# A change to a kernel

A Trainium2 kernel in raw Bass for eight cores. Each change is traced through the code before it is run; then its result is given, and at the end why.

## The inputs

From the reference program:

~~~python
kernel_name = 'mk_decoder_postln_d2_seqx_r8_70b428'
~~~

The reference program's inputs, by name, type and shape, before any split over the cores:

~~~text
x: float32 [8, 256, 128]
ctx_1024: float32 [8, 512, 128]
L0_attn_Wq: float32 [128, 128]
L0_attn_bq: float32 [128]
L0_attn_Wk: float32 [128, 128]
L0_attn_bk: float32 [128]
L0_attn_Wv: float32 [128, 128]
L0_attn_bv: float32 [128]
L0_attn_Wo: float32 [128, 128]
L0_attn_norm_w: float32 [8]
L0_xattn_Wq: float32 [128, 128]
L0_xattn_bq: float32 [128]
L0_xattn_Wk: float32 [128, 128]
L0_xattn_bk: float32 [128]
L0_xattn_Wv: float32 [128, 128]
L0_xattn_bv: float32 [128]
L0_xattn_Wo: float32 [128, 128]
L0_xattn_bo: float32 [128]
L0_ffn_w1: float32 [512, 128]
L0_ffn_conv_w: float32 [512, 1, 3]
L0_ffn_conv_b: float32 [512]
L0_ffn_w2: float32 [128, 512]
L1_attn_wq: float32 [128, 128]
L1_attn_wk: float32 [128, 128]
L1_attn_wv: float32 [128, 128]
L1_attn_wgq: float32 [128, 64]
L1_attn_wgk: float32 [128, 64]
L1_attn_wgv: float32 [128, 64]
L1_attn_r_out_w: float32 [64, 128]
L1_attn_gate_local_w: float32 [16, 8]
L1_attn_gate_remote_w: float32 [16, 8]
L1_attn_w_out: float32 [128, 128]
L1_xattn_ln_g: float32 [128]
L1_xattn_ln_b: float32 [128]
L1_xattn_cln_g: float32 [128]
L1_xattn_cln_b: float32 [128]
L1_xattn_Wq: float32 [128, 1024]
L1_xattn_Wkv: float32 [128, 128]
L1_xattn_Wo: float32 [1024, 128]
L1_xattn_Wff1: float32 [128, 1024]
L1_xattn_Wff2: float32 [512, 128]
L1_ffn_up: float32 [8, 256, 128]
L1_ffn_gate: float32 [8, 256, 128]
L1_ffn_down: float32 [8, 128, 256]
L1_ffn_router: float32 [8, 128]
L1_ffn_w_up_s: float32 [256, 128]
L1_ffn_w_gate_s: float32 [256, 128]
L1_ffn_w_down_s: float32 [128, 256]
~~~

## The kernel

This version passes the check below. Parts that the changes do not touch are left out, as marked.

~~~python
from contextlib import ExitStack
import numpy as np
import concourse.bass as bass
from concourse import mybir
F32 = mybir.dt.float32
F16 = mybir.dt.float16
BF16 = mybir.dt.bfloat16
ALU = mybir.AluOpType
ACT = mybir.ActivationFunctionType
AX = mybir.AxisListType
NCORES, S, D, SC = 8, 256, 128, 512
P = 128
NT = S // P
NK = SC // P
NH, DH = 16, 8
NG, HG = 4, 4
ROWS = P // HG
ONE_ROW = 3 * DH
HID = 512
NLH, NL = 8, 64
LCH = S // NL
WIN = 32
XH, XD = 16, 64
# ... lines 24 to 33 left out
UNITS = (NG, 2 * NG)
LAYER = sum(UNITS)
LATENT_BANK = (7, 0)
RING = 6
LAG = (3, 3, 3, 2, 3, 5)
LOW_LAG = (1, 2, 2, 0, 2, 2)
PER_GROUP = (1, 2)
# ... lines 41 to 55 stand in the diff
    (2, 1, 5): 2, (2, 1, 6): 1, (2, 1, 7): 2, (2, 1, 8): 10, (2, 1, 9): 8, (2, 1, 10): 4, ('ffn', 2): 27, 'hidden': 1,
    ('window', 0): 43, ('window', 4): 11, ('to_wide', 0): 8, ('to_wide', 1): 4, ('to_wide', 2): 34, 'norm': 34,
}
AT_00 = (0, 2, 3)
AT_01 = (2, 2, 5, 5, 6, 6, 7, 1, 1, 2, 3, 4, 8, 8, 10)
AT_10 = (0, 1, 3, 4, 5, 5, 6, 6)
AT_11 = (0, 3, 4, 9, 0, 1, 3, 9)
AT_20 = (0, 1, 1, 2, 4, 5)
AT_21 = (0, 1, 4, 4, 4, 5, 8, 8, 12)
def units_before(L, t):
    return LAYER * L + UNITS[0] * t
def groups_before(L, t):
    return NG * (NT * (L - 1) + t)
def tile(t):
    return slice(t * P, t * P + P)
# ... lines 71 to 91 left out
def decoder_program(nc, x, ctx, w, w12, rows, convrows, cst, out):
    with ExitStack() as st:
        def sb(name, shape, dt=F32):
            return st.enter_context(nc.sbuf_tensor(name, shape, dt))
# ... lines 96 to 99 left out
        sig = Signals()
# ... lines 101 to 125 left out
        wsum = sb("wsum", [P, 2])
        wcl = sb("wcl", [P, 4])
        ident = sb("ident", [P, P])
        ident16 = sb("ident16", [P, P], F16)
        identb = sb("identb", [P, P], BF16)
        ones = sb("ones", [P, P])
# ... lines 132 to 138 left out
        def weight(name):
            a, b = W_AT[name]
            return W[:, a:b]
# ... lines 142 to 144 left out
        def const(name):
            a, b = C_AT[name]
            return CST[:, a:b]
# ... lines 148 to 156 left out
        Z = sb("Z", [P, NT, D])
        XT = sb("XT", [P, S])
        ZT = sb("ZT", [P, S])
        XNT = sb("XNT", [P, S])
        CTXT = sb("CTXT", [P, S])
        CNT = sb("CNT", [P, SC])
# ... lines 163 to 169 left out
        QE = view(1, 2048, [NT, NH, ROWS], F16)
        KE = view(1, 2560, [NT, NH, ROWS], F16)
        Q0 = view(1, 3072, [NG, S], F16)
        K0 = view(1, 3584, [NG, S], F16)
        QT = sb("QT", [P, NG, S], F16)
        HL = sb("HL", [P, 2, 2, S], F16)
        SEL = sb("SEL", [P, 2, 2, NG * P], F16)
# ... lines 177 to 183 stand in the diff
        U = view(2, 2 * 1024, [NT, HID])
        HQ = sb("HQ", [P, NT, HID], BF16)
        HT = sb("HT", [P, NT, HID], BF16)
        XP = sb("XP", [P, 2 * NL])
        GQT = sb("GQT", [64, S])
        GKBD = sb("GKBD", [64, NLH * NL])
# ... lines 190 to 217 left out
        PS = st.enter_context(nc.psum_tensor("PS", [P, 8, 512], F32))
        def bank(k, lo=0, n=512):
            return PS[:, k, lo:lo + n]
        def sm(a, n):
            return SM[:, a:a + n]
        STATS, MV, VAR, VAR2, RSTD, RSTD2 = 0, 36, 48, 54, 486, 492
        SSUM, RMS2, QMAX = 64, 128, 416
# ... lines 225 to 236 left out
        def _(sp):
# ... lines 238 to 240 left out
            def load_rows(n):
                a, b = R_AT[R_LOADS[n][0][0]][0], R_AT[R_LOADS[n][-1][0]][1]
                sp.dma_start(R[:, a:b], rows[:, a:b].to_broadcast([P, b - a])).then_inc(sig[f"rows_in{n}"], 16)
# ... lines 244 to 251 left out
            sp.dma_start(CONV.rearrange("p k n -> p (k n)"), convrows.to_broadcast([P, 3 * HID])).then_inc(sig["conv_in"], 16)
# ... lines 253 to 257 left out
            sp.wait_ge(sig["stored"], 16 * NT)
        @block.tensor
# ... lines 260 to 265 stand in the diff
                for t in range(NT):
                    pe.wait_ge(sig[ready], counts[t])
                    ins = tr(bank(k, t * P, P), src[:, t, :], ident[:])
                ins.then_inc(sig[name], 1)
            def transpose_tile(src, t, name, ready, n):
                pe.wait_ge(sig[ready], n)
                tr(bank(t, 0, P), src[:, t, :], ident[:]).then_inc(sig[name], 1)
# ... lines 273 to 301 left out
            def shift_rows(L, t, g):
# ... lines 303 to 310 left out
                tr(bank(t).bitcast(F16)[:, 0:P], NMP[:, t, g, :], ident16[:]).then_inc(sig["nmT_ps"], 1)
            def scores(L, t, i):
                n, g, kt, nq = unit(L, t, i)
                if L:
                    pe.wait_ge(sig["qs"], groups_before(L, t) + g + 1)
                else:
                    pe.wait_ge(sig["k4_0"], t + 1)
                    pe.wait_ge(sig["qkT"], 2 * t + 2)
# ... lines 319 to 325 left out
                if masked:
                    a = 0 if kt == t else P
                    ins = mm(bank(4 + n % 2, 0, HG * nq), identb[:],
                             masks[:, L - 1, KEY_QUERY, a:a + nq].unsqueeze(1).to_broadcast([P, HG, nq]), start=False, stop=True)
                ins.then_inc(sig["st_ps"], 1)
                scored[0] = n + 1
            def weigh(L, t, i):
                n, g, kt, nq = unit(L, t, i)
                pe.wait_ge(sig["plo_pool" if on_pool(L, t, i) else "plo"], LOW_COUNT[L, t, i])
                if i == 0:
# ... lines 336 to 344 stand in the diff
                    for part in (0, 1):
                        w_ = halves(PN[:, n % RING, :], part)[:, j * nq:j * nq + nq]
                        mm(o, w_, v[:, 0, kt, h, 0:ncol], start=(i, j, part) == (0, 0, 0), stop=False, skip_group_check=True)
# ... lines 348 to 353 stand in the diff
                if g < NG:
                    shift_rows(L, t, g)
            def lead(L, t):
                return [lambda: maxima(L, t, 0), lambda: ahead(L, t, 0)]
            def attention(L, t, side=(), at=()):
                for i in range(UNITS[t] + LAG[2 * L + t]):
                    keep_warm((L, t, i))
                    if i < UNITS[t]:
                        if L and i % PER_GROUP[t] == 0:
# ... lines 363 to 377 stand in the diff
            def queries1(t):
                pe.wait_ge(sig["xT"], 2 + t + 1)
                mm(bank(t, P, P), weight("q1"), XT[:, tile(t)], start=True, stop=True).then_inc(sig["qc_ps"], 1)
            def query_stack(t):
                pe.wait_ge(sig["qc"], t + 1)
                stack(6 + t, QUERIES, t).then_inc(sig["q_ps"], 1)
            def maxima(L, t, g):
# ... lines 385 to 391 stand in the diff
            def hidden_bias(t):
                pe.wait_ge(sig["max"], LAYER)
                mm(bank(2 + t), ones[0:1, :], row("cb")[0:1, :], start=True, stop=False)
# ... lines 395 to 402 left out
            pe.wait_ge(sig["ident"], 1)
# ... lines 404 to 406 left out
            for t in range(NT):
                keep_warm(("qkv", t))
                pe.wait_ge(sig["xT"], t + 1)
                mm(bank(2 + t, 0, 384), XT[:, tile(t)], weight("qkv0"), start=True, stop=True).then_inc(sig["qkv_ps"], 1)
            transpose_tiles(CTX, 6, "cT_ps", "ctx_in", (16, 16))
            def stacks(t):
                keep_warm(("stacks", t))
                pe.wait_ge(sig["ident"], 2)
                pe.wait_ge(sig["qe" if t == 0 else "qe_pool"], 1)
                for n, e in enumerate((QE, KE)):
                    for g in range(NG):
                        ins = tr(bank(t).bitcast(F16)[:, (n * NG + g) * P:(n * NG + g) * P + P], e[:, t, HG * g:HG * g + HG, :], ident16[:])
                ins.then_inc(sig["qkT_ps"], 1)
            def keys1():
# ... lines 421 to 427 stand in the diff
                pe.wait_ge(sig["sel"], 1)
                stack(2 + t, KEYS_, t).then_inc(sig["k_ps"], 1)
            def values1():
# ... lines 431 to 444 stand in the diff
                keep_warm(("ffn", n))
# ... lines 446 to 453 left out
                hidden_tap(1, k)
# ... lines 455 to 467 stand in the diff
                for c in range(FFC):
                    ins = tr(bank(4 + t).bitcast(BF16)[:, c * P:c * P + P], HQ[:, t, c * P:c * P + P], identb[:])
# ... lines 470 to 476 left out
            def queries_keys2(t):
# ... lines 478 to 480 left out
                mm(bank(t, 2 * P, P), weight("k2"), XT[:, tile(t)], start=True, stop=True).then_inc(sig["qc_ps"], 1)
# ... lines 482 to 486 left out
            def values2(t):
                pe.wait_ge(sig["wg"], 1)
                pe.wait_ge(sig["q"], 2 + t + 1)
                mm(bank(t, 0, P), XT[:, tile(t)], weight("v2"), start=True, stop=True)
                mm(bank(t, P, 2 * NH), XT[:, tile(t)], WG[:], start=True, stop=True).then_inc(sig["v2_ps"], 1)
            def latent_stacks():
                pe.wait_ge(sig["xp"], 1)
                pe.wait_ge(sig["v2"], 2)
# ... lines 495 to 501 stand in the diff
                if t == 0:
                    pe.wait_ge(sig["k4_2"], 2)
                else:
                    pe.wait_ge(sig["qs"], groups_before(2, 0) + NG)
# ... lines 506 to 517 left out
            def latent_back(t):
                pe.wait_ge(sig["rem"], t + 1)
                tr(PS[0:64, LATENT_BANK[t], 0:P], REM[:, t, :], ident[:]).then_inc(sig["remT_ps"], 1)
            def latent_out(t):
                pe.wait_ge(sig["remT"], t + 1)
                mm(bank(LATENT_BANK[t], 0, P), REMT[:, tile(t)], weight("rout")[0:64, :], start=True, stop=True).then_inc(sig["rem2_ps"], 1)
# ... lines 524 to 654 left out
            for t in range(NT):
                ins = mm(bank(7, t * P, P), FF[:, 3, t * P:t * P + P], weight("ff2")[:, 3 * P:4 * P], start=False, stop=t == NT - 1,
                         skip_group_check=True)
# ... lines 658 to 660 left out
            transpose_tiles(X, 0, "xT_ps", "x5", (1, 2))
            pe.wait_ge(sig["xT"], 7)
# ... lines 663 to 672 stand in the diff
                for t in range(NT):
                    ins = mm(bank(4 + e // 2, (e % 2) * S + t * P, P), OHB[:, t, e:e + 1].to_broadcast([P, P]), identb[:], start=True, stop=True)
                if e % 2:
                    ins.then_inc(sig["mb_ps"], 1)
            for i in range(2):
                for part, c in enumerate((i, 2 + i)):
# ... lines 679 to 700 left out
        def _(act):
            f = nc.scalar.activation
            did = Steps("act_step")
            def nothing():
                pass
            def copy_xT(n, t=None):
                act.wait_ge(sig["xT_ps"], n)
                if t is None:
                    f(XT[:], bank(0, 0, S), ACT.Copy).then_inc(*did("xT"))
# ... lines 710 to 716 stand in the diff
                func, scale, bias = (ACT.Exp, float(DH) ** -0.5, LN_LIFT[:]) if L else (ACT.Square, LIFT / DH, 0.0)
                act.wait_ge(sig["st_ps"], n + 1)
                if n >= RING:
                    act.wait_ge(sig["pv_ps"], n - RING + 1)
                f(PN[:, n % RING, 0:HG * nq], bank(4 + n % 2, 0, HG * nq), func, scale=scale, bias=bias).then_inc(*did("p"))
            def attention(L, t, side=(), at=()):
                for i in range(UNITS[t] + LAG[2 * L + t]):
                    if i < UNITS[t]:
                        weights(L, t, i)
                    for step in [s for s, a in zip(side, at) if a == i]:
                        step()
            def high_queries1(t):
                act.wait_ge(sig["qc_ps"], t + 1)
                f(HL[:, 0, QUERIES, tile(t)], bank(t, P, P), ACT.Identity, bias=column(5)).then_inc(*did("qc_hi"))
            def copy_queries(k, n, t):
# ... lines 732 to 738 stand in the diff
                f(XST[:, 1 + t * P:1 + t * P + P], bank(t, 0, P), ACT.Copy).then_inc(*did("xsT"))
            def to_ffn(t):
                return [lambda: copy_zT(1, t), nothing, lambda: copy_xsT(t)]
# ... lines 742 to 745 left out
            def high_queries(t):
                act.wait_ge(sig["roped" if t == 0 else "roped_pool"], 1)
                for n, (e, parts) in enumerate(((KE, slice(0, 2)), (QE, slice(0, 3, 2)))):
                    f(e[:, t].rearrange("p h (a e) -> p h a e", e=DH)[:, :, parts, :],
                      QR[:, t, (1 - n) * D:(2 - n) * D].rearrange("p (h e) -> p h e", e=DH).unsqueeze(2).to_broadcast([P, NH, 2, DH]),
                      ACT.Copy).then_inc(*did("qkhi"))
# ... lines 752 to 754 left out
            def stacks(t):
                act.wait_ge(sig["qkT_ps"], t + 1)
                for n, dst in ((1, K0), (0, Q0)):
# ... lines 758 to 764 stand in the diff
                f(KS[:, :, tile(t)], bank(2 + t).rearrange("p (g n) -> p g n", g=NG), ACT.Identity, bias=const("one")).then_inc(*did("ks"))
# ... lines 766 to 771 stand in the diff
            stacks(0)
# ... lines 773 to 779 stand in the diff
                step()
# ... lines 781 to 789 stand in the diff
                act.wait_ge(sig["hT_ps"], t + 1)
                f(HT[:, t, :], bank(4 + t).bitcast(BF16)[:, 0:512], ACT.Copy).then_inc(*did("hT"))
            def high_parts2(t):
                act.wait_ge(sig["qc_ps"], 2 + t + 1)
                f(HL[:, 0, :, tile(t)], bank(t, P, 2 * P).rearrange("p (a n) -> p a n", a=2), ACT.Copy).then_inc(*did("qc_hi"))
            def gates2(t):
                act.wait_ge(sig["v2"], t + 1)
                f(GATE[:, t], bank(t, P, 2 * NH), ACT.Tanh, scale=0.5).then_inc(*did("gate"))
# ... lines 798 to 800 left out
            def latent_copy(t):
                act.wait_ge(sig["lpT_ps"], t + 1)
                f(LPT[:, t], bank(LATENT_BANK[t]), ACT.Copy).then_inc(*did("lpT"))
            def latent_back(t):
                act.wait_ge(sig["remT_ps"], t + 1)
                f(REMT[:, tile(t)], PS[0:64, LATENT_BANK[t], 0:P], ACT.Copy).then_inc(*did("remT"))
            def latent_out(t):
                act.wait_ge(sig["rem2_ps"], t + 1)
                f(REMO[:, t], bank(LATENT_BANK[t], 0, P), ACT.Copy).then_inc(*did("remo"))
# ... lines 810 to 839 left out
            def wide_row(c):
                act.wait_ge(sig["row_ps"], c + 1)
                f(QX[0:1, c, :], PS[0:1, 6, :], ACT.Copy).then_inc(*did("row"))
            def wide_exp(c, kt):
                act.wait_ge(sig["sx_ps"], NK * c + kt + 1)
                if c >= 2 and kt == 0:
                    act.wait_ge(sig["pvx_ps"], c - 1)
                f(PX[:, c % 2, kt, :], bank(3 + (NK * c + kt) % 2), ACT.Exp, scale=float(XD) ** -0.5, bias=LN_LIFT[:]).then_inc(*did("px"))
            def wide_oT(c):
                act.wait_ge(sig["oT_ps"], c + 1)
                f(OT[:, c, :], bank(6, 0, S), ACT.Copy).then_inc(*did("oT"))
# ... lines 851 to 855 left out
            for c in range(NP + 2):
                for kt in range(NK):
# ... lines 858 to 862 left out
                    if c < NP:
                        wide_exp(c, kt)
                if 2 <= c:
                    wide_oT(c - 2)
# ... lines 867 to 873 stand in the diff
                f(THM[:, i, :], bank(i, S, S), ACT.Tanh, scale=0.5).then_inc(*did("thm"))
        @block.gpsimd
        def _(pool):
            g_ = nc.gpsimd
            did = Steps("pool_step")
            def settle():
                pool.wait_ge(*did.latest())
            for m in (ident, identb, ident16):
                g_.memset(m[:], 0.0).then_inc(*did())
            g_.memset(LN_LIFT[:], float(np.log(LIFT))).then_inc(*did("lift_set"))
            pool.wait_ge(sig["pool_step"], 3)
            for m, name in ((ident, "ident"), (identb, "pool_set"), (ident16, "ident")):
                g_.affine_select(out=m[:], in_=m[:], compare_op=ALU.not_equal, fill=1.0, base=0, pattern=[[-1, P]],
# ... lines 887 to 894 stand in the diff
                    g_.tensor_tensor(sm(RSTD2 + b, width), sm(VAR2 + b, width), powm[:, 0:width], ALU.pow).then_inc(*did("rstd2"))
                g_.tensor_tensor(sm(RSTD + b, width), sm(VAR + b, width), powm[:, 0:width], ALU.pow).then_inc(*did("rstd"))
            def low_parts(L, t, i):
# ... lines 898 to 908 stand in the diff
                    if i < UNITS[t] and on_pool(L, t, i):
                        low_parts(L, t, i)
                    for step in [s for s, a in zip(side, at) if a == i]:
                        step()
            def nothing():
# ... lines 914 to 916 left out
            g_.memset(masks[:], 0.0).then_inc(*did())
            g_.memset(NMP[:], 0.0).then_inc(*did())
            settle()
            shapes = ((KEY_QUERY, 256, 1, 0), (QUERY_KEY0, 128, -1, 0), (QUERY_KEY1, 256, -1, P))
            for l in range(2):
                for k, n, sign, base in shapes:
                    m = masks[:, l, k, 0:n]
                    g_.affine_select(out=m, in_=m, compare_op=ALU.is_ge, fill=NEG, base=base,
                                     pattern=[[sign, n]], channel_multiplier=-sign).then_inc(*did())
            settle()
            for k, n, sign, base in shapes:
                m = masks[:, 1, k, 0:n]
                g_.affine_select(out=m, in_=m, compare_op=ALU.is_ge, fill=NEG, base=WIN - 1 - base,
                                 pattern=[[-sign, n]], channel_multiplier=sign).then_inc(*did("pool_set" if k == QUERY_KEY1 else None))
            g_.memset(VBD[:], 0.0).then_inc(*did())
            g_.memset(maskl[:], 0.0).then_inc(*did())
            g_.memset(V65[:], 1.0).then_inc(*did())
# ... lines 934 to 1004 left out
        def _(dve):
            v = nc.vector
            did = Steps("dve_step")
            def settle():
                dve.wait_ge(*did.latest())
            def norm_stats(src, tiles, block=0, again=False):
# ... lines 1011 to 1021 left out
                v.tensor_scalar(sm(VAR + b, n), var, EPS, None, ALU.add).then_inc(*did("var"))
                return did.count["var"]
            def norm_apply(dst, src, tiles, n, name, root=None):
                dve.wait_ge(sig["rstd" if root is None else "rstd2"], n)
                for t in tiles:
                    v.tensor_scalar(dst[:, t, :], src[:, t, :], sm(MV + 2 * t, 1), sm((RSTD if root is None else root) + t, 1), ALU.subtract, ALU.mult).then_inc(*did(name))
# ... lines 1028 to 1042 left out
            def head_stacks(L, t, src):
                for j in range(HG):
                    v.tensor_scalar(K4[L % 2][:, j, :, tile(t)], src[:, :, tile(t)], const("head")[:, j:j + 1], None, ALU.mult).then_inc(
                        *did(f"k4_{L}" if j == HG - 1 else None))
# ... lines 1047 to 1057 stand in the diff
                    maxima(L, t, g + 1)
                if g < NG:
                    shift(L, t, g)
            def lead(L, t):
                return [lambda: maxima(L, t, 0), lambda: ahead(L, t, 0)]
            def attention(L, t, side=(), at=()):
                for i in range(UNITS[t] + LAG[2 * L + t]):
                    if L and i < UNITS[t] and i % PER_GROUP[t] == 0:
                        ahead(L, t, i // PER_GROUP[t] + 1)
                    n = i - LOW_LAG[2 * L + t]
                    if 0 <= n < UNITS[t] and not on_pool(L, t, n):
                        low_parts(L, t, n)
                    for step in [s for s, a in zip(side, at) if a == i]:
                        step()
# ... lines 1072 to 1083 left out
            def weighed(L, t):
                dve.wait_ge(sig["pv_ps"], units_before(L, t) + UNITS[t])
                return bank(6 + t, 0, NH * 9).rearrange("p (h e) -> p h e", e=9), Z[:, t, :].rearrange("p (h e) -> p h e", e=DH)
            def nothing():
# ... lines 1088 to 1119 left out
            def rotated():
# ... lines 1121 to 1132 left out
                v.tensor_tensor(KE[:, 0, :, 16:24], kk, KE[:, 0, :, 0:8], ALU.subtract).then_inc(*did())
                dve.wait_ge(sig["qkhi"], 2)
                v.tensor_tensor(QE[:, 0, :, 8:16], qq, QE[:, 0, :, 0:8], ALU.subtract).then_inc(*did("qe"))
            def first_stacks(t):
                dve.wait_ge(sig["qkT"], 2 * t + 1)
                head_stacks(0, t, K0)
            def squared_norms():
                dve.wait_ge(sig["sq"], NT)
                v.tensor_reduce(sm(SSUM, 64), SQ[:].rearrange("p t (a e) -> p (t a) e", e=DH), AX.X, ALU.add).then_inc(*did())
                v.tensor_tensor(sm(QMAX, 64), sm(QMAX, 64), sm(QMAX, 64), ALU.mult).then_inc(*did())
                settle()
                v.tensor_scalar(sm(SSUM, 64), sm(SSUM, 64), 1.0 / DH, RMS_EPS, ALU.mult, ALU.add).then_inc(*did())
                settle()
                v.reciprocal(sm(SSUM, 64), sm(SSUM, 64)).then_inc(*did())
                settle()
# ... lines 1148 to 1168 stand in the diff
            def last_values():
                dve.wait_ge(sig["v1_hi"], 1)
                v.tensor_tensor(v9[1][1], V1.rearrange("p t (h e) -> p t h e", h=NH), v9[1][0], ALU.subtract).then_inc(*did("v1"))
            def weight_sums():
                dve.wait_ge(sig["w12_in"], 16)
                for n in range(2):
# ... lines 1175 to 1188 stand in the diff
                                       op0=ALU.add, op1=ALU.subtract).then_inc(*did("qc"))
            def to_second(t):
                return [lambda: first_out(t), lambda: residual(0, t), lambda: norm_apply(X, Y, (t,), norms[0, t], "x1"),
                        lambda: low_queries1(t), nothing]
            def second_stacks():
                dve.wait_ge(sig["ks"], 2)
                for j in range(HG):
                    v.tensor_scalar(K4[1][:, j], KS[:], const("head")[:, j:j + 1], None, ALU.mult).then_inc(*did("k4_1" if j == HG - 1 else None))
# ... lines 1197 to 1206 left out
            def second_out(t):
                src, z = weighed(1, t)
                v.reciprocal(sm(REC + 16 * t, 16), src[:, :, DH]).then_inc(*did())
                settle()
                v.tensor_tensor(z, src[:, :, 0:DH], sm(REC + 16 * t, 16).unsqueeze(2).to_broadcast([P, NH, DH]), ALU.mult).then_inc(*did("z"))
# ... lines 1212 to 1241 left out
            for t in range(NK):
                b = CTX_BLOCK + t
                v.tensor_scalar(CN[:, t, :], CTX[:, t, :], sm(MV + 2 * b, 1), sm(RSTD + b, 1), ALU.subtract, ALU.mult).then_inc(
                    *did("cn" if t == NK - 1 else None))
            for t in range(NT):
# ... lines 1247 to 1249 left out
                v.tensor_reduce(sm(AMAX + t, 1), U[:, t, :], AX.X, ALU.max, apply_absolute_value=True).then_inc(*did())
# ... lines 1251 to 1253 left out
                v.tensor_scalar(U[:, t, :], U[:, t, :], sm(SCALE + t, 1), ROUND, ALU.mult, ALU.add).then_inc(*did())
                settle()
                v.tensor_scalar(HQ[:, t, :], U[:, t, :], -ROUND, None, ALU.add).then_inc(*did("hq"))
            def wide_keys():
                dve.wait_ge(sig["khi"], 1)
# ... lines 1259 to 1265 stand in the diff
                v.tensor_tensor(V65[:, 1, :, 0:XD], vps, V65[:, 0, :, 0:XD], ALU.subtract).then_inc(*did("xkv"))
            wide_keys()
            for t in range(NT):
                dve.wait_ge(sig["f_ps"], t + 1)
                v.scalar_tensor_tensor(out=Y[:, t, :], in0=bank(t, 0, P), scalar=sm(DESCALE + t, 1), in1=X[:, t, :],
# ... lines 1271 to 1277 left out
            def chunk_sums(t):
                dve.wait_ge(sig["xT"], 4 + t + 1)
                a = slice(t * NL // 2, (t + 1) * NL // 2)
                v.tensor_reduce(XP[:, a], XT[:, tile(t)].rearrange("p (n a) -> p n a", a=LCH), AX.X, ALU.add).then_inc(*did())
                if t:
                    settle()
                    v.tensor_copy(XP[:, NL:2 * NL], XP[:, 0:NL]).then_inc(*did("xp"))
            def low_parts2(t):
                dve.wait_ge(sig["qc_hi"], 2 + t + 1)
                v.tensor_tensor(HL[:, 1, :, tile(t)], bank(t, P, 2 * P).rearrange("p (a n) -> p a n", a=2), HL[:, 0, :, tile(t)],
                                ALU.subtract).then_inc(*did("qc"))
            def keys2(t):
                dve.wait_ge(sig["k_ps"], 2 + t + 1)
                v.tensor_scalar(KS[:, :, tile(t)], bank(6 + t).rearrange("p (g n) -> p g n", g=NG), const("one"), None, ALU.add).then_inc(*did())
                settle()
                head_stacks(2, t, KS)
            def values2(t):
                dve.wait_ge(sig["v2_ps"], t + 1)
                ps = bank(t, 0, P).rearrange("p (h e) -> p h e", e=DH)
                v.tensor_copy(v9[2][0][:, t], ps).then_inc(*did())
# ... lines 1298 to 1304 stand in the diff
                    vals = PS[r, 1, S + NL:S + 2 * NL].rearrange("p (c b e) -> p c b e", c=4, b=2)[:, :, a, :]
                    v.tensor_scalar(VBD[r, :, 9 * a:9 * a + 8], vals, 1.0 / LCH, None, ALU.mult).then_inc(*did())
                v.tensor_tensor(GKBD[:].rearrange("p (h n) -> p h n", h=NLH), PS[0:64, 1, S:S + NL].unsqueeze(1).to_broadcast([64, NLH, NL]),
                                const("latm")[0:64, :].unsqueeze(2).to_broadcast([64, NLH, NL]), ALU.mult).then_inc(*did("latkv"))
            def latent_less_max(t):
                dve.wait_ge(sig["ls_ps"], t + 1)
                lsc = bank(LATENT_BANK[t]).rearrange("p (h n) -> p h n", n=NL)
                v.tensor_reduce(sm(LMAX + 8 * t, 8), lsc, AX.X, ALU.max).then_inc(*did())
                settle()
                v.tensor_tensor(LP[:, t].rearrange("p (h n) -> p h n", n=NL), lsc, sm(LMAX + 8 * t, 8).unsqueeze(2).to_broadcast([P, NLH, NL]),
                                ALU.subtract).then_inc(*did("ls"))
# ... lines 1316 to 1325 left out
            def remote():
                dve.wait_ge(sig["gate"], NT)
                v.tensor_scalar(sm(GSIG, 32 * NT), GATE[:].rearrange("p t n -> p (t n)"), 1.0, 0.5, ALU.add, ALU.mult).then_inc(*did())
# ... lines 1329 to 1333 left out
            def third_out(t):
                src, z = weighed(2, t)
# ... lines 1336 to 1416 left out
            dve.wait_ge(sig["y_ps"], NT)
# ... lines 1418 to 1424 stand in the diff
            idx = const("idx").unsqueeze(1).to_broadcast([P, NT, NE])
            v.tensor_reduce(mx, lg, AX.X, ALU.max).then_inc(*did())
            settle()
            v.tensor_tensor(eq, lg, mx.unsqueeze(2).to_broadcast([P, NT, NE]), ALU.is_equal).then_inc(*did())
# ... lines 1429 to 1433 left out
            v.tensor_tensor(eq, idx, first.unsqueeze(2).to_broadcast([P, NT, NE]), ALU.is_equal).then_inc(*did())
# ... lines 1435 to 1463 left out
def kernel(**inputs):
# ... lines 1465 to 1467 left out
    def chunks(a):
        return a.reshape(-1, P, a.shape[1]).transpose(1, 0, 2).reshape(P, -1)
    def cat(*a):
        return np.concatenate(a, axis=1)
    wkv = g["L1_xattn_Wkv"]
# ... lines 1473 to 1479 stand in the diff
        q2=g["L1_attn_wq"], k2=g["L1_attn_wk"], v2=g["L1_attn_wv"],
        gq=g["L1_attn_wgq"], gk=g["L1_attn_wgk"], gv=g["L1_attn_wgv"],
        rout=np.concatenate([g["L1_attn_r_out_w"]] * 2, axis=0), o2=g["L1_attn_w_out"],
        xk=cat(wkv[:, 0:XD], wkv[:, 0:XD]), xv=wkv[:, XD:], xq=np.concatenate([xq, xq], axis=2).reshape(D, XH * P),
        xo=chunks(g["L1_xattn_Wo"]), ff1=g["L1_xattn_Wff1"], ff2=chunks(g["L1_xattn_Wff2"]),
        router=g["L1_ffn_router"].T, ugs=cat(g["L1_ffn_w_up_s"].T, g["L1_ffn_w_gate_s"].T), downs=chunks(g["L1_ffn_w_down_s"].T),
# ... lines 1486 to 1500 left out
    constants = dict(
# ... lines 1502 to 1504 left out
        tri=p[:, None] <= p[None, :],
# ... lines 1506 to 1517 left out
    ins = {k: nc.dram_tensor(f"in_{k}", a.shape, mybir.dt.from_np(a.dtype), kind="ExternalInput").ap() for k, a in per_core[0].items()}
# ... lines 1519 to 1523 left out
~~~

## The check

Each version is built for the chip and then run in the instruction-level simulator with its race detector on. The run must end, and the outputs must be finite and agree with the reference within bounds. A version can fail by a data race, a semaphore race, a deadlock, NaN or inf, wrong values, a read of memory that it has not written, or a refusal by the build. The simulator fills memory that was never written with NaN and refuses most reads of bytes that still belong to an earlier tile.

## Change 1, to the kernel above

~~~diff
--- before.py
+++ after.py
@@ -41,15 +41,25 @@
 def unit(L, t, i):
     g, kt = (i, 0) if t == 0 else (i // 2, i % 2 if L < 2 else 1 - i % 2)
     return LAYER * L + UNITS[0] * t + i, g, kt, WIN if (L, t, kt) == (2, 1, 0) else P
-ON_POOL = (10, 236, 2, 178, 2, 204)
+ON_POOL = (10, 170, 2, 178, 2, 204)
 def on_pool(L, t, i):
     return ON_POOL[2 * L + t] >> i & 1 == 1
+def on_diagonal(t, i):
+    return t == 0 or i % 2 == 1
+SINGLE_PS = {name: n + 1 for n, name in enumerate(("kc", "rmsT", "v1", "wsum", "cnT", "xk", "xv", "g", "rt", "us"))}
 LOW_COUNT, low_made = {}, [0, 0]
-for L_ in range(3):
+for L_ in (1, 2):
     for t_ in range(2):
         for i_ in range(UNITS[t_]):
             low_made[on_pool(L_, t_, i_)] += 1
             LOW_COUNT[L_, t_, i_] = low_made[on_pool(L_, t_, i_)]
+CAUSAL_COUNT, causal_made = {}, [0, 0]
+for t_ in range(2):
+    for i_ in range(UNITS[t_]):
+        if on_diagonal(t_, i_):
+            causal_made[on_pool(0, t_, i_)] += 1
+            CAUSAL_COUNT[t_, i_] = causal_made[on_pool(0, t_, i_)]
+HEAD_STEP = HG * ROWS + DH
 FILL = {
     'start': 10, ('qkv', 1): 1, ('stacks', 0): 28, ('stacks', 1): 1, (0, 0, 0): 49, (0, 0, 1): 8, (0, 0, 5): 8, (1, 0, 4): 2,
     (1, 0, 5): 2, (1, 1, 5): 12, (1, 1, 6): 12, (1, 1, 7): 24, (1, 1, 8): 24, (1, 1, 9): 12, (1, 1, 10): 12, (2, 1, 4): 12,
@@ -177,7 +187,10 @@
         KS = sb("KS", [P, NG, S], F16)
         K4 = [sb("K4", [P, HG, NG, S], F16), view(4, 0, [HG, NG, S], F16)]
         V0 = sb("V0", [P, NT, D])
-        V9 = [sb(f"V9_{n}", [P, 2, NT, NH, DH + 1], F16) for n in range(3)]
+        V9 = {n: sb(f"V9_{n}", [P, 2, NT, NH, DH + 1], F16) for n in (1, 2)}
+        VP = sb("VP", [P, NT, NG * HEAD_STEP])
+        RMST = sb("RMST", [P, S])
+        RMSQ = sb("RMSQ", [P, NT, P])
         NMP = sb("NMP", [P, NT, NG, P], F16)
         PN = view(3, 0, [RING, 512])
         TH = view(2, 1 * 1024, [NT, HID])
@@ -260,6 +273,11 @@
         def _(pe):
             mm = nc.tensor.matmul
             tr = nc.tensor.transpose
+            done_once = [0]
+            def single(name):
+                done_once[0] += 1
+                assert SINGLE_PS[name] == done_once[0]
+                return sig["single_ps"], 1
             def nothing():
                 pass
             def transpose_tiles(src, k, name, ready, counts):
@@ -336,9 +354,7 @@
                     pe.wait_ge(sig[f"v{L}"], NT if (L, t) == (2, 1) else 1)
                     if (L, t) == (2, 1):
                         pe.wait_ge(sig["remo"], 1)
-                    if (L, t) == (0, 0):
-                        pe.wait_ge(sig["cT"], 1)
-                ncol, v = (DH + 1 if L else DH), V9[L]
+                ncol, v = DH + 1, V9[L]
                 for j in range(HG):
                     h = HG * g + j
                     o = bank(6 + t, h * 9, ncol)[0:nq]
@@ -348,6 +364,27 @@
                         ins = mm(o[:, 0:DH], w_, v[:, 1, kt, h, 0:DH], start=False, stop=(i, j, part) == (UNITS[t] - 1, HG - 1, 1),
                                  skip_group_check=True)
                 ins.then_inc(sig["pv_ps"], 1)
+            def weigh_squares(t, i):
+                n, g, kt, nq = unit(0, t, i)
+                if on_diagonal(t, i):
+                    pe.wait_ge(sig["causal_pool" if on_pool(0, t, i) else "causal"], CAUSAL_COUNT[t, i])
+                else:
+                    pe.wait_ge(sig["p"], n + 1)
+                if i == 0:
+                    pe.wait_ge(sig["v0"], 1)
+                    if t == 0:
+                        pe.wait_ge(sig["cT"], 1)
+                for j in range(HG):
+                    a = g * HG * ROWS + j * ROWS
+                    ins = mm(PS[j * ROWS:(j + 1) * ROWS, 6 + t, 0:P], VP[:, kt, a:a + ROWS], PN[:, n % RING, j * P:(j + 1) * P],
+                             start=i == 0, stop=i == UNITS[t] - 1, skip_group_check=True)
+                ins.then_inc(sig["pv_ps"], 1)
+            def square_scales():
+                pe.wait_ge(sig["rms"], 1)
+                pe.wait_ge(sig["qkT"], 2)
+                for t in range(NT):
+                    ins = tr(bank(0, t * P, P), RMSQ[:, t, :], ident[:])
+                ins.then_inc(*single("rmsT"))
             def ahead(L, t, g):
                 if g + 1 < NG:
                     maxima(L, t, g + 1)
@@ -363,15 +400,21 @@
                             ahead(L, t, i // PER_GROUP[t] + 1)
                         scores(L, t, i)
                     if i >= LAG[2 * L + t]:
-                        weigh(L, t, i - LAG[2 * L + t])
+                        if L:
+                            weigh(L, t, i - LAG[2 * L + t])
+                        else:
+                            weigh_squares(t, i - LAG[2 * L + t])
                     for step in [s for s, a in zip(side, at) if a == i]:
                         step()
             def out_transpose(L, t):
                 if (L, t) == (2, 0):
                     pe.wait_ge(sig["remo"], 2)
-                transpose_tile(Z, t, "zT_ps", "z", 2 * L + t + 1)
+                transpose_tile(Z, t, "zT_ps", "z", 2 * (L - 1) + t + 1)
             def out_project(L, t):
-                pe.wait_ge(sig["zT"], 2 * L + t + 1)
+                if L:
+                    pe.wait_ge(sig["zT"], 2 * (L - 1) + t + 1)
+                else:
+                    pe.wait_ge(sig["zT0"], t + 1)
                 mm(bank(t, P, P), ZT[:, tile(t)], weight(("o0", "o1", "o2")[L]), start=True, stop=True).then_inc(sig["o_ps"], 1)
             def x_transpose(t, ready, n):
                 transpose_tile(X, t, "xT_ps", ready, t + 1)
@@ -385,7 +428,7 @@
                 for u in range(g * PER_GROUP[t], (g + 1) * PER_GROUP[t]):
                     maxima_scores(L, t, u)
             def to_second(t):
-                return [lambda: out_transpose(0, t), lambda: out_project(0, t), lambda: x_transpose(t, "x1", 0),
+                return [nothing, lambda: out_project(0, t), lambda: x_transpose(t, "x1", 0),
                         lambda: queries1(t), lambda: query_stack(t)]
             def to_ffn(t):
                 return [lambda: out_transpose(1, t), lambda: out_project(1, t), lambda: transpose_tile(Y, t, "xsT_ps", "xs", t + 1)]
@@ -421,7 +464,7 @@
                 pe.wait_ge(sig["cT"], 1)
                 pe.wait_ge(sig["w_in1"], 16)
                 pe.wait_ge(sig["qkv_used"], 1)
-                mm(bank(2, 0, S), weight("k1"), CTXT[:], start=True, stop=True).then_inc(sig["kc_ps"], 1)
+                mm(bank(2, 0, S), weight("k1"), CTXT[:], start=True, stop=True).then_inc(*single("kc"))
             def key_stack(t):
                 pe.wait_ge(sig["kc"], 1)
                 pe.wait_ge(sig["qkv_used"], t + 1)
@@ -431,14 +474,14 @@
                 pe.wait_ge(sig["qkT"], 4)
                 for t in range(NT):
                     ins = mm(bank(1, t * P, P), CTXT[:, tile(t)], weight("v1"), start=True, stop=True)
-                ins.then_inc(sig["v1_ps"], 1)
+                ins.then_inc(*single("v1"))
             def weight_sums():
                 pe.wait_ge(sig["wabs"], 1)
                 pe.wait_ge(sig["v1_raw"], 1)
-                mm(bank(1, 0, 2), ones[:], wsum[:], start=True, stop=True).then_inc(sig["wsum_ps"], 1)
+                mm(bank(1, 0, 2), ones[:], wsum[:], start=True, stop=True).then_inc(*single("wsum"))
             stacks(0)
             attention(0, 0, [nothing, lambda: stacks(1), keys1], AT_00)
-            attention(0, 1, [lambda: key_stack(0), lambda: key_stack(1), nothing, values1, nothing, nothing, weight_sums] + to_second(0) + lead(1, 0) + to_second(1)[:1], AT_01)
+            attention(0, 1, [lambda: key_stack(0), lambda: key_stack(1), square_scales, values1, nothing, nothing, weight_sums] + to_second(0) + lead(1, 0) + to_second(1)[:1], AT_01)
             attention(1, 0, to_second(1)[1:] + lead(1, 1) + to_ffn(0)[:1], AT_10)
             attention(1, 1, [nothing, nothing] + to_ffn(0)[1:] + [nothing] * 3 + [lambda: hidden_bias(0)], AT_11)
             for n, step in enumerate(to_ffn(1)):
@@ -455,13 +498,13 @@
             pe.wait_ge(sig["cn"], 1)
             for k in range(NK):
                 ins = tr(bank(6, k * P, P), CN[:, k, :], ident[:])
-            ins.then_inc(sig["cnT_ps"], 1)
+            ins.then_inc(*single("cnT"))
             pe.wait_ge(sig["cnT"], 1)
             pe.wait_ge(sig["w_in3"], 16)
-            mm(bank(7), weight("xk"), CNT[:], start=True, stop=True).then_inc(sig["xk_ps"], 1)
+            mm(bank(7), weight("xk"), CNT[:], start=True, stop=True).then_inc(*single("xk"))
             for k in range(NK):
                 ins = mm(bank(6, k * XD, XD), CNT[:, k * P:k * P + P], weight("xv"), start=True, stop=True)
-            ins.then_inc(sig["xv_ps"], 1)
+            ins.then_inc(*single("xv"))
             for t in range(NT):
                 keep_warm(("hq", t), 4 + t)
                 pe.wait_ge(sig["hq"], t + 1)
@@ -495,7 +538,7 @@
                 pe.wait_ge(sig["gate"], 2)
                 mm(PS[0:64, 1, 0:S], weight("gq"), XT[:], start=True, stop=True)
                 mm(PS[0:64, 1, S:S + NL], weight("gk"), XP[:, 0:NL], start=True, stop=True)
-                mm(PS[:, 1, S + NL:S + 2 * NL], XP[:], weight("gv"), start=True, stop=True).then_inc(sig["g_ps"], 1)
+                mm(PS[:, 1, S + NL:S + 2 * NL], XP[:], weight("gv"), start=True, stop=True).then_inc(*single("g"))
             def latent_scores(t):
                 pe.wait_ge(sig["gqT"], 1)
                 pe.wait_ge(sig["latent_set"], 1)
@@ -663,10 +706,10 @@
             pe.wait_ge(sig["w_in4"], 16)
             for t in range(NT):
                 ins = mm(bank(1, t * NE, NE), XT[:, t * P:t * P + P], weight("router"), start=True, stop=True)
-            ins.then_inc(sig["rt_ps"], 1)
+            ins.then_inc(*single("rt"))
             for c in range(4):
                 ins = mm(bank(2 + c // 2, (c % 2) * S, S), weight("ugs")[:, c * P:c * P + P], XT[:], start=True, stop=True)
-            ins.then_inc(sig["us_ps"], 1)
+            ins.then_inc(*single("us"))
             keep_warm("chosen", 4)
             pe.wait_ge(sig["oh"], 1)
             for e in range(NE):
@@ -710,7 +753,7 @@
                 else:
                     f(XT[:, tile(t)], bank(t, 0, P), ACT.Copy).then_inc(*did("xT"))
             def copy_zT(L, t):
-                act.wait_ge(sig["zT_ps"], 2 * L + t + 1)
+                act.wait_ge(sig["zT_ps"], 2 * (L - 1) + t + 1)
                 f(ZT[:, tile(t)], bank(t, 0, P), ACT.Copy).then_inc(*did("zT"))
             def weights(L, t, i):
                 n, g, kt, nq = unit(L, t, i)
@@ -732,7 +775,7 @@
                 act.wait_ge(sig["q_ps"], n)
                 f(QT[:, :, tile(t)], bank(k).rearrange("p (g n) -> p g n", g=NG), ACT.Copy).then_inc(*did("q"))
             def to_second(t):
-                return [lambda: copy_zT(0, t), nothing, lambda: copy_xT(2 + t + 1, t), lambda: high_queries1(t),
+                return [nothing, nothing, lambda: copy_xT(2 + t + 1, t), lambda: high_queries1(t),
                         lambda: copy_queries(6 + t, t + 1, t)]
             def copy_xsT(t):
                 act.wait_ge(sig["xsT_ps"], t + 1)
@@ -758,7 +801,7 @@
                     f(dst[:, :, tile(t)], bank(t).bitcast(F16)[:, n * 512:n * 512 + 512].rearrange("p (g n) -> p g n", g=NG),
                       ACT.Copy).then_inc(*did("qkT"))
             def high_keys():
-                act.wait_ge(sig["kc_ps"], 1)
+                act.wait_ge(sig["single_ps"], SINGLE_PS["kc"])
                 f(HL[:, 0, KEYS_, :], bank(2, 0, S), ACT.Identity, bias=column(4)).then_inc(*did("kc_hi"))
             def copy_keys(t):
                 act.wait_ge(sig["k_ps"], t + 1)
@@ -766,6 +809,9 @@
             def high_values():
                 act.wait_ge(sig["v1_raw"], 1)
                 f(V9[1][:, 0, :, :, 0:DH], V1.rearrange("p t (h e) -> p t h e", h=NH), ACT.Copy).then_inc(*did("v1_hi"))
+            def square_scales():
+                act.wait_ge(sig["single_ps"], SINGLE_PS["rmsT"])
+                f(RMST[:], bank(0, 0, S), ACT.Copy).then_inc(*did("rmsT"))
             high_queries(0)
             act.wait_ge(sig["cT_ps"], 1)
             f(CTXT[:], bank(6, 0, S), ACT.Copy).then_inc(*did("cT"))
@@ -773,7 +819,7 @@
             squares(0)
             squares(1)
             attention(0, 0, [lambda: high_queries(1), lambda: stacks(1), high_keys], AT_00)
-            attention(0, 1, [lambda: copy_keys(0), lambda: copy_keys(1), nothing, nothing, high_values, nothing, nothing] + to_second(0) + [nothing, nothing] + to_second(1)[:1], AT_01)
+            attention(0, 1, [lambda: copy_keys(0), lambda: copy_keys(1), square_scales, nothing, high_values, nothing, nothing] + to_second(0) + [nothing, nothing] + to_second(1)[:1], AT_01)
             attention(1, 0, to_second(1)[1:] + [nothing, nothing] + to_ffn(0)[:1], AT_10)
             attention(1, 1, [nothing, nothing] + to_ffn(0)[1:], AT_11)
             for step in to_ffn(1):
@@ -781,9 +827,9 @@
             for t in range(NT):
                 act.wait_ge(sig["h_ps"], t + 1)
                 f(TH[:, t], bank(2 + t), ACT.Tanh, scale=0.5).then_inc(*did("th"))
-            act.wait_ge(sig["cnT_ps"], 1)
+            act.wait_ge(sig["single_ps"], SINGLE_PS["cnT"])
             f(CNT[:], bank(6), ACT.Identity, scale=column(2), bias=column(3)).then_inc(*did("cnT"))
-            act.wait_ge(sig["xk_ps"], 1)
+            act.wait_ge(sig["single_ps"], SINGLE_PS["xk"])
             f(KHL[0:64, :], PS[0:64, 7, :], ACT.Copy).then_inc(*did())
             f(KHX[64:128, :], PS[64:128, 7, :], ACT.Copy).then_inc(*did("khi"))
             for t in range(NT):
@@ -867,7 +913,7 @@
                 if c + 1 < NP:
                     wide_row(c + 1)
             copy_xT(7)
-            act.wait_ge(sig["us_ps"], 1)
+            act.wait_ge(sig["single_ps"], SINGLE_PS["us"])
             f(THS[:].rearrange("p c n -> p (c n)"), bank(3), ACT.Tanh, scale=0.5).then_inc(*did("ths"))
             for i in range(2):
                 act.wait_ge(sig["ug_ps"], i + 1)
@@ -887,8 +933,9 @@
                                  channel_multiplier=1).then_inc(*did(name))
             g_.memset(powm[:], -0.5).then_inc(*did())
             g_.memset(ones[:], 1.0).then_inc(*did("pool_set"))
-            for n in range(3):
+            for n in (1, 2):
                 g_.memset(V9[n][:, 0, :, :, DH:DH + 1], 1.0).then_inc(*did())
+            g_.memset(VP[:], 0.0).then_inc(*did("vp_set"))
             def inverse_root(width, b=0, again=False):
                 pool.wait_ge(sig["var"], did.count.get("rstd", 0) + 1)
                 if again:
@@ -898,11 +945,11 @@
                 n, g, kt, nq = unit(L, t, i)
                 a = PN[:, n % RING, 0:HG * nq]
                 pool.wait_ge(sig["p"], n + 1)
-                if L == 0 and kt == t:
+                if L == 0:
                     a3 = a.rearrange("p (j n) -> p j n", j=HG)
                     g_.affine_select(out=a3, in_=a3, compare_op=ALU.is_ge, fill=0.0, base=0, pattern=[[0, HG], [1, P]],
-                                     channel_multiplier=-1).then_inc(*did())
-                    settle()
+                                     channel_multiplier=-1).then_inc(*did("causal_pool"))
+                    return
                 g_.tensor_tensor(halves(a, 1), a, halves(a, 0), ALU.subtract).then_inc(*did("plo_pool"))
             def attention(L, t, side=(), at=()):
                 for i in range(UNITS[t] + LAG[2 * L + t]):
@@ -1047,11 +1094,13 @@
             def low_parts(L, t, i):
                 n, g, kt, nq = unit(L, t, i)
                 a = PN[:, n % RING, 0:HG * nq]
+                if L == 0 and not on_diagonal(t, i):
+                    return
                 dve.wait_ge(sig["p"], n + 1)
-                if L == 0 and kt == t:
+                if L == 0:
                     a3 = a.rearrange("p (j n) -> p j n", j=HG)
-                    v.tensor_tensor(a3, a3, const("tri").unsqueeze(1).to_broadcast([P, HG, P]), ALU.mult).then_inc(*did())
-                    settle()
+                    v.tensor_tensor(a3, a3, const("tri").unsqueeze(1).to_broadcast([P, HG, P]), ALU.mult).then_inc(*did("causal"))
+                    return
                 v.tensor_tensor(halves(a, 1), a, halves(a, 0), ALU.subtract).then_inc(*did("plo"))
             def ahead(L, t, g):
                 if g + 1 < NG:
@@ -1148,21 +1197,25 @@
                 v.scalar_tensor_tensor(out=sm(RMS2, 64), in0=sm(SSUM, 64), scalar=1.0 / LIFT, in1=sm(QMAX, 64), op0=ALU.mult,
                                        op1=ALU.mult).then_inc(*did())
                 settle()
-            v9 = [[V9[n][:, part, :, :, 0:DH] for part in range(2)] for n in range(3)]
+            v9 = {n: [V9[n][:, part, :, :, 0:DH] for part in range(2)] for n in V9}
             def first_values():
-                v04 = V0[:].rearrange("p t (h e) -> p t h e", e=DH)
-                rk = sm(RMS2, 64).rearrange("p (t a h) -> p t a h", t=NT, a=2)[:, :, 1, :]
-                v.tensor_tensor(v04, v04, rk.unsqueeze(3).to_broadcast([P, NT, NH, DH]), ALU.mult).then_inc(*did())
-                settle()
-                v.tensor_copy(v9[0][0], v04).then_inc(*did())
-                settle()
-                v.tensor_tensor(v9[0][1], v04, v9[0][0], ALU.subtract).then_inc(*did("v0"))
+                dve.wait_ge(sig["vp_set"], 1)
+                for t in range(NT):
+                    places = VP[:, t, :].rearrange("p (g c) -> p g c", c=HEAD_STEP)[:, :, 0:HG * ROWS].rearrange(
+                        "p g (j c) -> p g j c", c=ROWS)[:, :, :, 0:DH]
+                    rk = sm(RMS2 + 32 * t + NH, NH).rearrange("p (g j) -> p g j", j=HG)
+                    v.tensor_tensor(places, V0[:, t].rearrange("p (g j e) -> p g j e", j=HG, e=DH),
+                                    rk.unsqueeze(3).to_broadcast([P, NG, HG, DH]), ALU.mult).then_inc(*did("v0" if t else None))
+                for t in range(NT):
+                    v.tensor_copy(RMSQ[:, t, :].rearrange("p (j g e) -> p j g e", j=HG, e=DH),
+                                  sm(RMS2 + 32 * t, NH).rearrange("p (g j) -> p j g", j=HG).unsqueeze(3).to_broadcast([P, HG, NG, DH])).then_inc(
+                                      *did("rms" if t else None))
             def low_keys():
                 dve.wait_ge(sig["kc_hi"], 1)
                 v.scalar_tensor_tensor(out=HL[:, 1, KEYS_, :], in0=bank(2, 0, S), scalar=column(4), in1=HL[:, 0, KEYS_, :],
                                        op0=ALU.add, op1=ALU.subtract).then_inc(*did("kc"))
             def raw_values1():
-                dve.wait_ge(sig["v1_ps"], 1)
+                dve.wait_ge(sig["single_ps"], SINGLE_PS["v1"])
                 dve.wait_ge(sig["rows_in1"], 16)
                 v.tensor_tensor(V1, bank(1, 0, S).rearrange("p (t n) -> p t n", t=NT), row("bv1").unsqueeze(1).to_broadcast([P, NT, D]),
                                 ALU.add).then_inc(*did("v1_raw"))
@@ -1175,14 +1228,15 @@
                     v.tensor_reduce(wsum[:, n:n + 1], RAW12[:, n * HID:(n + 1) * HID], AX.X, ALU.add,
                                     apply_absolute_value=True).then_inc(*did("wabs" if n else None))
             def weight_scales():
-                dve.wait_ge(sig["wsum_ps"], 1)
+                dve.wait_ge(sig["single_ps"], SINGLE_PS["wsum"])
                 v.tensor_scalar(wcl[:, 0:2], bank(1, 0, 2), 1.0 / (D * HID), 1e-5, ALU.mult, ALU.max).then_inc(*did())
                 settle()
                 v.reciprocal(wcl[:, 2:4], wcl[:, 0:2]).then_inc(*did("wcl"))
                 settle()
             def first_out(t):
-                src, z = weighed(0, t)
-                v.tensor_tensor(z, src[:, :, 0:DH], sm(RMS2 + 32 * t, 16).unsqueeze(2).to_broadcast([P, NH, DH]), ALU.mult).then_inc(*did("z"))
+                dve.wait_ge(sig["pv_ps"], units_before(0, t) + UNITS[t])
+                dve.wait_ge(sig["rmsT"], 1)
+                v.tensor_tensor(ZT[:, tile(t)], bank(6 + t, 0, P), RMST[:, tile(t)], ALU.mult).then_inc(*did("zT0"))
             def low_queries1(t):
                 dve.wait_ge(sig["qc_hi"], t + 1)
                 v.scalar_tensor_tensor(out=HL[:, 1, QUERIES, tile(t)], in0=bank(t, P, P), scalar=column(5), in1=HL[:, 0, QUERIES, tile(t)],
@@ -1259,7 +1313,7 @@
                 dve.wait_ge(sig["wide_set"], 1)
                 v.tensor_tensor(KHL[64:128, :], PS[64:128, 7, :], KHX[64:128, :], ALU.subtract).then_inc(*did())
             def wide_values():
-                dve.wait_ge(sig["xv_ps"], 1)
+                dve.wait_ge(sig["single_ps"], SINGLE_PS["xv"])
                 vps = bank(6, 0, NK * XD).rearrange("p (k d) -> p k d", k=NK)
                 v.tensor_copy(V65[:, 0, :, 0:XD], vps).then_inc(*did())
                 settle()
@@ -1298,7 +1352,7 @@
                 settle()
                 v.tensor_tensor(v9[2][1][:, t], ps, v9[2][0][:, t], ALU.subtract).then_inc(*did("v2"))
             def latent_stacks():
-                dve.wait_ge(sig["g_ps"], 1)
+                dve.wait_ge(sig["single_ps"], SINGLE_PS["g"])
                 dve.wait_ge(sig["latent_set"], 1)
                 for a in range(2):
                     r = slice(64 * a, 64 * a + 64)
@@ -1418,7 +1472,7 @@
             v.tensor_tensor(Y[:], bank(7, 0, S).rearrange("p (t n) -> p t n", t=NT), X[:], ALU.add).then_inc(*did())
             settle()
             norm_apply(X, Y, range(NT), norm_stats(Y, range(NT)), "x5")
-            dve.wait_ge(sig["rt_ps"], 1)
+            dve.wait_ge(sig["single_ps"], SINGLE_PS["rt"])
             lg = bank(1, 0, NT * NE).rearrange("p (t e) -> p t e", t=NT)
             mx, first = sm(LOGMAX, 2), sm(FIRST, 2)
             eq = sm(ONEHOT, 16).rearrange("p (t e) -> p t e", t=NT)
@@ -1473,7 +1527,7 @@
     up, gate, down = g["L1_ffn_up"], g["L1_ffn_gate"], g["L1_ffn_down"]
     xq = g["L1_xattn_Wq"].reshape(D, XH, XD)
     pieces = dict(
-        qkv0=cat(g["L0_attn_Wq"].T, g["L0_attn_Wk"].T, g["L0_attn_Wv"].T), o0=g["L0_attn_Wo"].T,
+        qkv0=cat(g["L0_attn_Wq"].T, g["L0_attn_Wk"].T, g["L0_attn_Wv"].T), o0=g["L0_attn_Wo"].T.reshape(NG, HG, DH, D).transpose(1, 0, 2, 3).reshape(D, D),
         k1=g["L0_xattn_Wk"].T, v1=g["L0_xattn_Wv"].T, q1=g["L0_xattn_Wq"].T, o1=g["L0_xattn_Wo"].T,
         cols=np.stack([g["L1_xattn_ln_g"], g["L1_xattn_ln_b"], g["L1_xattn_cln_g"], g["L1_xattn_cln_b"],
                        g["L0_xattn_bk"], g["L0_xattn_bq"]], axis=1),
~~~

### Trace

**1. Diff inventory.**
- Constants: `ON_POOL[1]` goes 236 to 170. `on_diagonal`, `SINGLE_PS`, `CAUSAL_COUNT` and `HEAD_STEP` = 136 are new, and `LOW_COUNT` covers layers 1 and 2 only.
- Buffers: `V9` loses entry 0. `VP` [P,2,544], `RMST` [P,256] and `RMSQ` [P,2,128] are added.
- PE: `single` puts ten one-shot increments on `single_ps`. `weigh_squares` replaces `weigh` for layer 0 (banks 6 and 7). `square_scales` transposes `RMSQ` into bank 0.
- PE: the layer-0 `out_transpose` goes, and `out_project(0, t)` waits on `zT0`. `zT` and `z` counts are rebased by 2.
- PE lists: slot 2 of the `attention(0, 1)` side list becomes `square_scales`.
- ACT: `SINGLE_PS` waits, a new `square_scales` (bank 0 to `RMST`, `rmsT`), and `copy_zT(0, t)` removed.
- Pool: `VP` is cleared, with `vp_set`. The causal mask increments `causal_pool`.
- DVE: mask with `causal`; `first_values` writes `VP` and `RMSQ`; `first_out` writes `ZT` and increments `zT0`.
- Host: the rows of `o0` are permuted.

**2. Does the VP window pick out one head?** Head (g, j) is written at g·136 + j·32, that is g·128 + j·32 + 8g. The read window starts at `a = g * HG * ROWS + j * ROWS` = g·128 + 32j and is 32 wide. For (0,0) the data is at column 0 of its window; for (1,2) it is at 200 in window 192..223, local 8; for (3,3) at 504 in window 480..511, local 24. Each window holds one head and 24 zeros. The last element is 511, inside 544. Zeros come from `g_.memset(VP[:], 0.0)`, ordered by `dve.wait_ge(sig["vp_set"], 1)`.

**3. Are accumulation and row order right?** Output rows are 32j + 8g + e, and the four g add into the same 32 partitions of quadrant j. `start=i == 0` is issued once per quadrant. The Trainium skill's PSUM page says a first matmul clears bits over the bank times the quadrants written, so j = 1 does not disturb j = 0. `RMSQ` uses `"p (j g e)"`, and `o0` is transposed `(1, 0, 2, 3)` to (j, g, e). These agree, so the arithmetic is consistent.

**4. Do the causal counts match?** For t = 0, mask 10 sends units 1 and 3 to Pool and 0 and 2 to DVE. For t = 1, 170 = 0b10101010 sends units 1, 3, 5 and 7 to Pool, exactly the diagonal ones (`i % 2 == 1`, kt = 1). Totals are `causal` 2 and `causal_pool` 6, with increments in unit order. Off-diagonal units wait on `p` at n + 1 and are not modified. Slot reuse remains guarded by `act.wait_ge(sig["pv_ps"], n - RING + 1)`.

**5. Does `single_ps` follow PE order?** `keys1` at step 3 of `AT_00` gives 1. In `attention(0, 1)` the zip pairs slots 2 and 3 (`square_scales`, `values1`) with `AT_01` values 5 and 5, giving 2 and 3. `weight_sums` at 7 gives 4. Then come cnT, xk, xv, g, rt and us, as in the tuple. The assert holds, and only PE increments this semaphore.

**6. Is bank 0 free for the transposes?** `stacks(0)` wrote bank 0, and ACT's two copies raise `qkT` to 2. PE's `square_scales` waits on exactly `pe.wait_ge(sig["qkT"], 2)`. The later writer is `out_project(0, 0)` on columns 128..255; it must follow ACT's read, and it would through `zT0` and `rmsT`. That chain calls for looking at where each piece sits in its queue.

**7. Can `out_project(0, 0)` ever be released?** The PE side list of `attention(0, 1)` is, in order: `key_stack(0)`, `key_stack(1)`, `square_scales`, `values1`, nothing, nothing, `weight_sums`, the five of `to_second(0)`, the two of `lead(1, 0)`, and one of `to_second(1)`, 15 entries. `AT_01 = (2, 2, 5, 5, 6, 6, 7, 1, 1, 2, 3, 4, 8, 8, 10)` also has 15, and the diff does not touch it.

The pairing is:
- i = 1: `nothing` and `out_project(0, 0)`
- i = 2: both key stacks and `x_transpose`
- i = 3: `queries1(0)`
- i = 4: `query_stack(0)`
- i = 5: `square_scales` and `values1`

So on PE's queue the wait of `out_project(0, 0)`, `pe.wait_ge(sig["zT0"], t + 1)` = 1, stands four iterations ahead of the transposes in `square_scales`.

Who raises `zT0`? Only `first_out`, which first does `dve.wait_ge(sig["rmsT"], 1)`. Who raises `rmsT`? Only ACT's `square_scales`, which waits `act.wait_ge(sig["single_ps"], SINGLE_PS["rmsT"])`, that is 2. Who raises `single_ps` from 1 to 2? Only PE's `square_scales` at i = 5.

PE at i = 1 therefore waits for DVE, DVE for ACT, and ACT for a PE instruction behind the blocked wait. The cycle is closed.

**8. Could something break the cycle?** Before the change, the i = 1 steps were `out_transpose(0, 0)` and `out_project(0, 0)`, waiting on `z` and `zT`. DVE's former `first_out` needed only `pv_ps` and `RMS2`, so no PE work at i = 5 was required. A reordering of PE cannot help: the skill's tensor engine page limits reordering to weight loads pulled ahead, matmuls keep program order, and a sequencer wait holds the queue behind it. DVE's side list is left out of the print, but its position is immaterial since `first_out` itself holds the `rmsT` wait. ACT's list puts `square_scales` at i = 5 too, which changes nothing, because its `single_ps` wait cannot be met.

**9. Remaining places.** SBUF grows by 4352 + 1024 + 1024 − 1152 = 5248 bytes per partition; the total cannot be formed from the printed lines. The `places` operand has three free dims, and both DVE inputs start at partition 0. `zT_ps` is rebased by 2 on ACT, matching the two removed transposes. `z` drops its layer-0 increments and its wait is rebased alike. No earlier fault appears.

**10. Weighing.** The arithmetic and counts hold. The circular wait of step 7 is met on every schedule, early in the second tile of the first attention: `zT0` to `rmsT` to `single_ps` ≥ 2, back to PE. The forecast is that the kernel stops in a deadlock there, before any output exists. The residual doubt is the space total.

Verdict before the run: it deadlocks (chance of passing: 3 in 100).

### Result

The version deadlocked.

~~~text
DeadlockException: Deadlock detected!
simulate(): machine quiescent with 26 timeline(s) still parked — deadlock:
  core 0 I-2710: parked on SemWait { wait: SyncWait { sync_type: semaphore, id: 124, ant_name: Some("st_ps"), wait_mode: sem_ge_imm, wait_value: Some(7), wait_reg: None }, receive_overhead_ns: 4 }
  core 0 I-280: parked on SemWait { wait: SyncWait { sync_type: semaphore, id: 134, ant_name: Some("zT0"), wait_mode: sem_ge_imm, wait_value: Some(1), wait_reg: None }, receive_overhead_ns: 29 }
  core 0 I-3109: parked on SemWait { wait: SyncWait { sync_type: semaphore, id: 245, ant_name: Some("var"), wait_mode: sem_ge_imm, wait_value: Some(1), wait_reg: None }, receive_overhead_ns: 35 }
[cut]
~~~

## Trying a fix

Step 7 of the trace found this circular wait. The message shows PE held on `zT0` at 1 in `out_project(0, 0)`. `st_ps` at 7 is ACT waiting for unit 6, whose scores PE has not reached. The third line waits for `var` at 1; the rest is cut. `square_scales` must precede `out_project(0, 0)` on PE and ACT.

~~~diff
--- before.py
+++ after.py
@@ -482,5 +482,5 @@
             stacks(0)
             attention(0, 0, [nothing, lambda: stacks(1), keys1], AT_00)
-            attention(0, 1, [lambda: key_stack(0), lambda: key_stack(1), square_scales, values1, nothing, nothing, weight_sums] + to_second(0) + lead(1, 0) + to_second(1)[:1], AT_01)
+            attention(0, 1, [lambda: key_stack(0), lambda: key_stack(1), nothing, values1, nothing, nothing, weight_sums, square_scales] + to_second(0)[1:] + lead(1, 0) + to_second(1)[:1], AT_01)
             attention(1, 0, to_second(1)[1:] + lead(1, 1) + to_ffn(0)[:1], AT_10)
             attention(1, 1, [nothing, nothing] + to_ffn(0)[1:] + [nothing] * 3 + [lambda: hidden_bias(0)], AT_11)
@@ -820,5 +820,5 @@
             squares(1)
             attention(0, 0, [lambda: high_queries(1), lambda: stacks(1), high_keys], AT_00)
-            attention(0, 1, [lambda: copy_keys(0), lambda: copy_keys(1), square_scales, nothing, high_values, nothing, nothing] + to_second(0) + [nothing, nothing] + to_second(1)[:1], AT_01)
+            attention(0, 1, [lambda: copy_keys(0), lambda: copy_keys(1), nothing, nothing, high_values, nothing, nothing, square_scales] + to_second(0)[1:] + [nothing, nothing] + to_second(1)[:1], AT_01)
             attention(1, 0, to_second(1)[1:] + [nothing, nothing] + to_ffn(0)[:1], AT_10)
             attention(1, 1, [nothing, nothing] + to_ffn(0)[1:], AT_11)
~~~

Both lists keep 15 entries, and `square_scales` takes the empty slot at i = 1, just before `out_project(0, 0)`. PE order stays kc, rmsT, v1, so `SINGLE_PS` holds. The wait on `rms` should be met, since `first_values` raises it right after `v0`, which tile 0 already needed. Bank 0 is free once `qkT` reaches 2. The residual risk is the left-out DVE order, or a later race or wrong value that the deadlock hid. Chance of passing: 87 in 100.

The patched version passed the check.

The pass confirms that the cycle is gone; the patched version was not run on a chip. The patch cures the fault. It gives up only the later place of the transposes at i = 5. The cause says "must precede `out_project(0, 0)` on PE and ACT", but ACT issues no `out_project`: there the limit is `weights(0, 1, 2)`. A call on both engines between `attention(0, 0)` and `attention(0, 1)` is another place. The forecast leaves DVE's left-out order open.

## Why change 1 failed

The rule comes from the code: an in-order queue cannot pass a wait whose count depends on an instruction behind it. Before the change, `first_out` took its scales straight from `RMS2` on DVE, so no PE work at i = 5 stood between `pv_ps` and `out_project(0, 0)`.

A chip would hang too (not run): the semaphore waits themselves close the cycle, and the Trainium skill's tensor engine page allows only weight loads to be pulled ahead, with matmuls in program order.

The trace in hindsight. The forecast was right. Step 7 decided it, by pairing the 15 steps with the 15 entries of `AT_01` and following the waits back to PE.

Step 6 is false where it says "The later writer is `out_project(0, 0)`": in the failing version that step stands at i = 1, ahead of the transposes at i = 5. Step 7 puts that order right, and in the patched version the transposes do come first.

Steps 7 and 10 route the cycle through ACT's `single_ps` wait. That dependence is real, but the message shows ACT held earlier, at `st_ps`, also owed by PE behind its wait.

The space doubt of steps 9 and 10 is settled: the patched version built and ran. Step 8's remark on DVE's list holds without the left-out lines, because the printed `first_out` itself carries the `rmsT` wait. The run showed no second fault.

To carry over. When a change adds a wait to a consumer, find the producer's place in each engine's side list and `AT_` table, and check that it is issued before the first wait that depends on the consumer. The `AT_` entry sets the iteration, and position in the list orders only the steps of one iteration.
